# A change to a kernel

A Trainium2 kernel in raw Bass for eight cores. Each change is traced through the code before it is run; then its result is given, and at the end why.

## The inputs

From the reference program:

~~~python
kernel_name = 'mk_metaformer_d1_conv_nchw384_898b98'
~~~

The reference program's inputs, by name, type and shape, before any split over the cores:

~~~text
x: float32 [4, 384, 64, 64]
L0_conv_ln_w: float32 [96]
L0_conv_ln_b: float32 [96]
L0_conv_w_qkv: float32 [128, 96]
L0_conv_bn1_g: float32 [128]
L0_conv_bn1_b: float32 [128]
L0_conv_bn1_m: float32 [128]
L0_conv_bn1_v: float32 [128]
L0_conv_w_proj: float32 [384, 384]
L0_conv_bn2_g: float32 [384]
L0_conv_bn2_b: float32 [384]
L0_conv_bn2_m: float32 [384]
L0_conv_bn2_v: float32 [384]
L0_ffn_c_fc_1: float32 [1536, 32]
L0_ffn_c_fc_2: float32 [1, 12]
L0_ffn_c_proj_1: float32 [32, 1536]
L0_ffn_c_proj_2: float32 [12, 1]
~~~

## The kernel

This version passes the check below. Parts that the changes do not touch are left out, as marked.

~~~python
from contextlib import ExitStack
from itertools import chain
import numpy as np
import concourse.bass as bass
from concourse import mybir
F32, F16, BF16 = mybir.dt.float32, mybir.dt.float16, mybir.dt.bfloat16
ALU = mybir.AluOpType
ACT = mybir.ActivationFunctionType
AX = mybir.AxisListType
ds = bass.ds
B, C, H, W = 4, 384, 64, 64
N = H * W
# ... lines 13 to 15 left out
P = 128
PD, QK = 96, 16
QKV = 2 * QK + PD
KT = C // P
CH = 512
NCH = N // CH
NG = OWN // CH
TPC = CH // P
SKIP = C - PD
NT = N // P
DFF, DR, DB = 1536, 32, 12
JT = DFF // P
NSTK = 6 * QK
NROW = NSTK + 3
VP = 2 * PD + 2
# ... lines 31 to 34 left out
RING = 4
LN_IN_EPS, LN_ATTN_EPS, LN_FFN_EPS, BN_EPS = 1e-6, 1e-5, 1e-5, 1e-5
F16_TOP = 2.0 ** 14
SKIP_SCALE = 2.0 ** 9
# ... lines 39 to 41 left out
SCALE = QK ** -0.5
# ... lines 43 to 47 left out
NMX = TPC * NCH
LEAD = 3
SKIP_AT = (1, 3, 4, 7)
assert len(SKIP_AT) == NG
MAX_AT = [2, 0, 3, 3, 2, 2, 0, 3, 3, 3, 1, 0, 3, 3, 2, 2]
MAX_ROWS_AT = 11
FINISH_AT = (3, 5, 8, 13, 14)
LAST_FINISH_AT = (3, 5, 8, 10, 11)
# ... lines 56 to 62 stand in the diff
assert sum(PRODUCTS_AHEAD) + sum(PRODUCTS_AT) == (NG - 1) * TPC * TERMS
DOWN_AFTER, Z_COPY_AFTER, Z_TURN_AFTER, LAST_TURN_AT = 6, 15, 19, (8, 10, 11)
EARLY_TURNS = {0: (0, 0, 5), 1: (0, 1, 4), 2: (0, 2, 5), 3: (1, 0, 4), 4: (1, 1, 5), 5: (1, 2, 4)}
EARLY_PRODUCTS, PRODUCTS_FROM = 6, 6
EARLY_OUT = (8, 9, 11, 12)
NORMALISE_AT, SPLIT_AT = 13, 15
WP_SCALED_AT, WP_HIGH_AT, WP_LOW_AT = (0, 4), (0, 8), (2, 13)
# ... lines 70 to 72 left out
Z_BANK = 3
TILE_BANKS = (4, 5, 7)
TURN_BANK = 6
Z_AT = CH // 2
# ... lines 77 to 90 left out
def build(nc, A):
    ctx = ExitStack()
    with ctx:
        def sb(name, shape, dt=F32):
            return ctx.enter_context(nc.sbuf_tensor(name, shape, dt))
        def sem(name):
            return ctx.enter_context(nc.semaphore(name))
# ... lines 98 to 104 left out
        bias_qkv = sb("bias_qkv", [P, QKV])
        wp_hi = sb("wp_hi", [P, KT, C], F16)
        wp_lo = sb("wp_lo", [P, KT, C], F16)
        wp_raw = sb("wp_raw", [P, KT, C])
        fc_raw = sb("fc_raw", [P, DFF])
        fc1 = sb("fc1", [3 * DR, DFF], F16)
        p1t = sb("p1t", [P, JT, DR])
        p2_row = sb("p2_row", [P, C])
        sum_parts = sb("sum_parts", [P, DR])
        fold = sb("fold", [P, C])
        gelu_scale = sb("gelu_scale", [P, 1])
        binv_row = sb("binv_row", [P, C])
        shift_row = sb("shift_row", [P, C])
# ... lines 118 to 123 left out
        xm_hi = sb("xm_hi", [P, NG * TPC, C], F16)
        xm_lo = sb("xm_lo", [P, NG * TPC, C], F16)
        xtok = sb("xtok", [P, NCH, TPC, C])
        wide = sb("wide", [P, N])
        xch = wide[0:PD, :]
        cent = wide[:, 0:TPC * C].rearrange("p (t c) -> p t c", t=TPC)
        xc = [half_kb.bitcast(F16).rearrange("p (k a n) -> p k a n", k=KT, a=2)
              for half_kb in (wide[:, TPC * C:2 * TPC * C], fc_raw[:, :])]
        zs = wide[:, 3072:3584]
        pool32 = sb("pool32", [P, 8192])
        p32 = pool32[:, 0:RING * UW].rearrange("p (r n) -> p r n", r=RING)
        p_hi = pool32[:, 4096:6144].bitcast(F16).rearrange("p (r n) -> p r n", r=RING)
        p_lo = pool32[:, 6144:8192].bitcast(F16).rearrange("p (r n) -> p r n", r=RING)
        gel = pool32[:, 0:JT * CH].rearrange("p (j n) -> p j n", j=JT)
        spread = pool32[:, JT * CH:JT * CH + TPC * C].rearrange("p (t c) -> p t c", t=TPC)
        skip = sb("skip", [P, 2, TPC, SKIP])
        qkvf = sb("qkvf", [P, 2, TPC, QKV])
        qkf = sb("qkf", [P, 2, TPC, 2 * QK])
        rest = sb("rest", [P, 2, TPC, 2 * QK])
        parts = sb("parts", [P, 2, TPC, 3, 2 * QK], BF16)
        stk = sb("stk", [P, 2, TPC, 2 * P], BF16)
        bst = sb("bst", [P, 2, TPC, 2, 6])
        mv = sb("mv", [P, NCH, TPC, 2, 2])
        var = sb("var", [P, 2, 2, TPC])
# ... lines 148 to 153 stand in the diff
        nms = sb("nms", [P, TPC, 3], BF16)
        acs = sb("acs", [P, TPC, VP])
        attn = sb("attn", [P, TPC, PD])
        rsum = sb("rsum", [P, TPC])
        cst = sb("cst", [P, 2, TPC, 6])
        cmv = sb("cmv", [P, 2, TPC, 2])
        cvar = sb("cvar", [P, 2, TPC])
        crstd = sb("crstd", [P, 2, TPC])
        ur = sb("ur", [P, TPC, DR])
        uf = sb("uf", [P, 2, TPC, DR])
        us = sb("us", [P, 2, TPC, 3 * DR], F16)
        uc = sb("uc", [3 * DR, 2, CH], F16)
        ztok = sb("ztok", [P, 2, TPC, DR])
        raw_qkv = sb("raw_qkv", [P, PD])
        ln = sb("ln", [P, 2 * PD])
        bn1 = sb("bn1", [P, 4])
        bn2 = sb("bn2", [P, 2, KT])
        bvar = sb("bvar", [P, 4])
        binv = sb("binv", [P, 4])
        sc = sb("sc", [P, 16])
        diag = sb("diag", [P, P])
        raw_f = pool32[:, 0:384]
        diag_bn = pool32[:, 384:768].rearrange("p (k n) -> p k n", k=KT)
        bn_mean = pool32[:, 768:1152]
        w1 = pool32[:, 1920:2016]
        junk = pool32[:, 2016:2112]
        diag_top = pool32[0:4, 2112:2116]
        ps = ctx.enter_context(nc.psum_tensor("ps", [P, 8, 512], F32))
# ... lines 182 to 187 stand in the diff
        bn_var_ready = sem("bn_var_ready")
        w1_ready = sem("w1_ready")
        tau_ready = sem("tau_ready")
        tops_ready = sem("tops_ready")
        row_copied = sem("row_copied")
        wp_scaled = sem("wp_scaled")
        wp_high = sem("wp_high")
        fc_high = sem("fc_high")
        shift_step = sem("shift_step")
        mean_scaled = sem("mean_scaled")
# ... lines 198 to 201 left out
        qkv_loaded = sem("qkv_loaded")
        fc_ready = sem("fc_ready")
        x_arrived = [sem(f"x_arrived{j}") for j in range(NCH)]
# ... lines 205 to 208 left out
        a_skip = sem("a_skip")
        qkv_ready = sem("qkv_ready")
        qkv_scaled = sem("qkv_scaled")
        qk_biased = sem("qk_biased")
        qk_split = sem("qk_split")
        q_stacked = sem("q_stacked")
        k_stacked = sem("k_stacked")
        stk_turned = sem("stk_turned")
        stk_copied = sem("stk_copied")
        skip_f = sem("skip_f")
# ... lines 219 to 223 left out
        exp_done = sem("exp_done")
        high_act = sem("high_act")
        high_dve = sem("high_dve")
        low_dve = sem("low_dve")
# ... lines 228 to 259 left out
        stored = sem("stored")
        xtok_v = A["xtok"].rearrange("(t p) c -> p t c", p=P)
        out_v = A["out"].rearrange("(t p) c -> p t c", p=P)
        block = ctx.enter_context(nc.Block())
        @block.sync
        def _(sp):
# ... lines 266 to 277 stand in the diff
                if RESULTS_DVE[q]:
                    sp.wait_ge(out_dve, sum(len(r) for r in RESULTS_DVE[:q + 1]))
                sp.dma_start(out_v[:, q * TPC:(q + 1) * TPC, :], xtok[:, q, :, :]).then_inc(stored, 16)
            dve_before, pool_before = (sum(len(r) for r in of[:NG - 1]) for of in (RESULTS_DVE, RESULTS_POOL))
            for t in LAST_STORES:
                if t in RESULTS_POOL[-1]:
                    sp.wait_ge(out_pool, pool_before + RESULTS_POOL[-1].index(t) + 1)
                else:
                    sp.wait_ge(out_dve, dve_before + RESULTS_DVE[-1].index(t) + 1)
                sp.dma_start(out_v[:, (NG - 1) * TPC + t, :], xtok[:, NG - 1, t, :]).then_inc(stored, 16)
            sp.wait_ge(stored, 16 * (NG - 1 + TPC))
        @block.tensor
        def _(pe):
# ... lines 291 to 295 left out
            def set_up_scales():
# ... lines 297 to 299 left out
                mm(ps[0:PD, SET_UP_BANK, 0:1], ident[:, 2 * QK:], sc[:, 3:4], start=True, stop=True)
# ... lines 301 to 304 left out
            def qkv_products(j):
                pe.wait_ge(x_arrived[j], 32)
                if j >= 2:
                    pe.wait_ge(qkv_scaled, j - 1)
                for t in range(TPC):
                    last = mm(ps[:, j % 2, t * QKV:(t + 1) * QKV], xch[:, j * CH + t * P:j * CH + (t + 1) * P], w_qkv[:, :],
                              start=True, stop=True)
                last.then_inc(qkv_ready, 1)
            def turn_stacks(j):
                pe.wait_ge(k_stacked, j + 1)
                if j < NG:
                    pe.wait_ge(q_stacked, j + 1)
# ... lines 317 to 319 left out
                for t in range(TPC):
                    last = pe.transpose(bk[0:NROW, t * P:(t + 1) * P], stk[:, j % 2, t, 0:NROW], ident_b[:, :])
                    if j < NG:
                        last = pe.transpose(bk[0:NSTK, CH + t * P:CH + (t + 1) * P], stk[:, j % 2, t, P:P + NSTK],
                                            ident_b[:, :])
                last.then_inc(stk_turned, 1)
            def max_tile(gq, g, idx):
                t, c = divmod(idx, NCH)
# ... lines 328 to 337 left out
            def max_rows(gq):
                pe.wait_ge(mx_free, gq * MXC + NMX + 1)
                pe.wait_ge(nm_step, (gq + 1) * 6)
                for t in range(TPC):
                    last = pe.transpose(bank16(4, BF16)[0:3, t * P:(t + 1) * P], nms[:, t, :], ident_b[:, :])
                last.then_inc(mx_ready, 1)
            def scores(gq, g, i):
# ... lines 345 to 348 left out
                for h in range(KPU):
                    kt = KPU * i + h
                    last = mm(ps[:, 2 * (i % 2) + h, :], ks[0:NROW, kt * P:(kt + 1) * P], qs[0:NROW, ds(g * CH, CH)],
                              start=True, stop=True)
                last.then_inc(st_ready, 1)
            def values(gq, i, between=None):
                if i in POOL_LOW:
                    pe.wait_ge(low_pool, (gq + 1) * len(POOL_LOW) + (POOL_LOW.index(i) + 1))
                else:
                    pe.wait_ge(low_dve, (gq + 1) * len(DVE_LOW) + (DVE_LOW.index(i) + 1))
                if i == 0 and gq >= 1:
                    pe.wait_ge(acs_ready, gq * 2)
                for h in range(KPU):
# ... lines 362 to 364 left out
                    for t in range(TPC):
# ... lines 366 to 369 left out
                        last = mm(acc[:, 0:PD + 1], p_lo[:, i % RING, at:at + P], vs[:, kt, 0:PD + 1],
                                  start=False, stop=(kt == NT - 1), skip_group_check=True)
                last.then_inc(pv_done, 1)
# ... lines 373 to 399 left out
            def turn_input(q, k, bank):
# ... lines 401 to 409 left out
                for part, src in ((0, xm_hi), (1, xm_lo)):
                    for t in range(TPC):
                        last = pe.transpose(bk[:, part * CH + t * P:part * CH + (t + 1) * P],
                                            src[:, q * TPC + t, k * P:(k + 1) * P], ident_h[:, :])
                last.then_inc(xt_ready, 1)
            def project(q):
                terms = [(part, k, w) for k in range(KT) for part, w in ((0, wp_hi), (0, wp_lo), (1, wp_hi))]
                for t in range(TPC):
                    bk = ps[:, tile_bank(q, t), 0:C]
                    for n, (part, k, w) in enumerate(terms):
# ... lines 420 to 431 left out
                        last = mm(bk, xc[q % 2][:, k, part, t * P:(t + 1) * P], w[:, k, :], start=(n == 0), stop=(n == TERMS - 1))
                        if n == TERMS - 1:
                            last.then_inc(y_ready, 1)
                        yield
            def turn_u(q):
# ... lines 437 to 439 left out
                for t in range(TPC):
                    last = pe.transpose(bank16(u_bank(q), F16)[0:3 * DR, t * P:(t + 1) * P], us[:, q % 2, t, :], ident_h[:, :])
                last.then_inc(ut_ready, 1)
            def up(q, j):
                n = q * JT + j
# ... lines 445 to 452 left out
            def down(q, r):
                pe.wait_ge(g_ready, q * JT + 4 * r + 4 + len(UP_BANKS))
                if r == 0 and q >= 1:
                    pe.wait_ge(z_copied, q)
                for c in range(4):
                    last = mm(ps[c * DR:(c + 1) * DR, Z_BANK, :], p1t[:, 4 * r + c, :], gel[:, 4 * r + c, :],
                              start=(r == 0), stop=(r == JT // 4 - 1), tile_position=(0, c * DR))
                last.then_inc(down_done, 1)
            def turn_z(q):
# ... lines 462 to 464 left out
                for t in range(TPC):
                    last = mm(ps[:, TURN_BANK, Z_AT + t * DR:Z_AT + (t + 1) * DR], zs[:, t * P:(t + 1) * P], sum_parts[:, :],
                              start=True, stop=True)
                last.then_inc(zt_ready, 1)
            def phase_c():
                products = chain(*(project(q) for q in range(1, NG)))
                for n in range(NG * JT + Z_TURN_AFTER - JT + 1):
                    q, j = divmod(n, JT)
# ... lines 473 to 478 left out
                    if n in LAST_TURN_AT:
                        turn_input(NG - 1, LAST_TURN_AT.index(n), TURN_BANK)
# ... lines 481 to 484 left out
                    if step == 0 and 0 <= done < NG * JT // 4:
                        down(*divmod(done, JT // 4))
                    if n >= Z_TURN_AFTER and (n - Z_TURN_AFTER) % JT == 0:
                        turn_z((n - Z_TURN_AFTER) // JT)
            def phase_b():
                pe.wait_ge(v_lo, NCH)
# ... lines 491 to 494 left out
                        max_tile(1, 1, idx)
                for g in range(NG):
                    group(g, g, min(2, NG - 1 - g))
            set_up_qkv()
            pe.wait_ge(w_qkv_ready, 1)
            qkv_products(0)
# ... lines 501 to 509 stand in the diff
                first_max_chunk(j)
            phase_b()
            phase_c()
# ... lines 513 to 536 stand in the diff
                s = j % 2
                act.wait_ge(qkv_ready, j + 1)
                act.wait_ge(a_rstd, j + 1)
                if j >= 2:
                    act.wait_ge(v_lo, j - 1)
                    act.wait_ge(qk_biased, 2 * (j - 1))
                for t in range(TPC):
                    last = act.activation(qkvf[:, s, t, :], ps[:, j % 2, t * QKV:(t + 1) * QKV], ACT.Copy,
                                          scale=rstd[:, j, 1, t:t + 1])
                last.then_inc(qkv_scaled, 1)
                act.wait_ge(qkv_scaled, j + 1)
# ... lines 548 to 554 stand in the diff
                    last = act.activation(skip[:, s, t, :], xtok[:, j, t, PD:C], ACT.Relu,
                                          bias=skip_b[:, s, t:t + 1], scale=skip_s[:, s, t:t + 1])
                last.then_inc(skip_f, 1)
                act.wait_ge(skip_f, j + 1)
                act.activation(xm_hi[:, ds(j * TPC, TPC), PD:C], skip[:, s, :, :], ACT.Copy).then_inc(skip_hi, 1)
            def stack_k(j):
                s = j % 2
                act.wait_ge(qk_split, 3 * (j + 1))
                if j >= 2:
                    act.wait_ge(stk_turned, j - 1)
                for lo, n in ((0, 3), (3, 2), (5, 1)):
# ... lines 566 to 571 stand in the diff
                last = act.activation(ks[0:NROW, ds(j * CH, CH)], src[0:NROW, 0:CH], ACT.Copy)
                if j < NG:
                    last = act.activation(qs[0:NSTK, ds(j * CH, CH)], src[0:NSTK, CH:2 * CH], ACT.Copy)
                last.then_inc(stk_copied, 1)
            def exponentials(gq, i):
                n = gq * NU + i
                scores = ps[:, 2 * (i % 2):2 * (i % 2) + 2, :]
# ... lines 579 to 584 left out
                if j in POOL_LOW:
                    act.wait_ge(low_pool, (gq + (1 if i >= RING else 0)) * len(POOL_LOW) + (POOL_LOW.index(j) + 1))
                else:
                    act.wait_ge(low_dve, (gq + (1 if i >= RING else 0)) * len(DVE_LOW) + (DVE_LOW.index(j) + 1))
                act.activation(p32[:, i % RING, :].rearrange("p (h n) -> p h n", h=KPU), scores, ACT.Exp,
                               scale=SCALE).then_inc(exp_done, 1)
            def group(g):
                for i in range(NU):
                    exponentials(g, i)
                    if (g, i) == WP_HIGH_AT:
                        act.wait_ge(wp_scaled, 1)
                        act.activation(wp_hi[:, :, :], wp_raw[:, :, :], ACT.Copy, scale=top[:, 5:6]).then_inc(wp_high, 1)
                    if (g, i) == FC_HIGH_AT:
                        act.activation(fc1[:, :], fc_raw[0:3 * DR, :], ACT.Copy, scale=top[0:3 * DR, 7:8]).then_inc(fc_high, 1)
            def gelu(q, j):
                n = q * JT + j
                act.wait_ge(h_ready, n + 1)
                if q >= 1 and j % 4 == 0:
                    act.wait_ge(down_done, (q - 1) * (JT // 4) + j // 4 + 1)
                act.activation(gel[:, j, :], ps[:, UP_BANKS[n % len(UP_BANKS)], :], ACT.Gelu, scale=gelu_scale[:, 0:1]).then_inc(g_ready, 1)
            def copy_z(q):
                act.wait_ge(down_done, (q + 1) * (JT // 4))
                if q >= 1:
                    act.wait_ge(zt_ready, q)
                act.activation(zs[:, :], ps[:, Z_BANK, :], ACT.Copy).then_inc(z_copied, 1)
            def copy_turned(q, k, bank):
                act.wait_ge(xt_ready, q * KT + k + 1)
                act.activation(xc[q % 2][:, k, :, :].rearrange("p a n -> p (a n)"), bank16(bank, F16),
                               ACT.Copy).then_inc(xt_copied, 1)
            def phase_c():
                for k in range(KT):
                    copy_turned(2, k, UP_BANKS[k])
                for n in range(NG * JT + Z_COPY_AFTER - JT + 1):
                    q, j = divmod(n, JT)
                    if q < NG:
                        gelu(q, j)
                    if n in LAST_TURN_AT:
                        copy_turned(NG - 1, LAST_TURN_AT.index(n), TURN_BANK)
                    if n >= Z_COPY_AFTER and (n - Z_COPY_AFTER) % JT == 0:
                        copy_z((n - Z_COPY_AFTER) // JT)
            def copy_row():
                act.wait_ge(set_pe, 2)
                act.activation(binv_row[:, :], ps[:, ROW_BANK, 0:C], ACT.Copy).then_inc(row_copied, 1)
            act.wait_ge(set_dve, 1)
            act.activation(table[:, :], ones[:, 0:1], ACT.Exp)
# ... lines 630 to 635 stand in the diff
                if j == NCH - 3:
# ... lines 637 to 643 stand in the diff
                group(g)
            act.activation(table[:, :], ones[:, 0:1], ACT.Gelu)
            phase_c()
        @block.vector
        def _(v):
            v.sem_inc(mx_free, 2)
            v.sem_inc(low_dve, len(DVE_LOW))
# ... lines 651 to 661 left out
            link(v.memset(stk[:, :, :, NSTK:NROW], 1.0))
            link(v.memset(vs[:, :, PD:PD + 1], 1.0))
            def center_qkv():
                v.wait_ge(qkv_loaded, 16 * N_QKV_LOADS)
                link(v.tensor_scalar(bvar[:, 0:1], bn1[:, 3:4], BN_EPS, None, ALU.add))
                v.sem_inc(bn_var_ready, 1)
                v.tensor_tensor(w1, raw_qkv[:, :], ln[:, 0:PD], ALU.mult)
                link(v.tensor_tensor(junk, raw_qkv[:, :], ln[:, PD:], ALU.mult))
                v.tensor_reduce(sc[:, 1:2], w1, AX.X, ALU.add)
                link(v.tensor_reduce(sc[:, 0:1], junk, AX.X, ALU.add))
                v.tensor_scalar(sc[:, 1:2], sc[:, 1:2], 1.0 / PD, None, ALU.mult)
# ... lines 673 to 675 left out
            def set_up_qkv():
                v.wait_ge(set_pool, 1)
                link(v.tensor_tensor(binv[:, 0:1], binv[:, 0:1], bn1[:, 0:1], ALU.mult))
                v.scalar_tensor_tensor(sc[:, 10:11], sc[:, 0:1], binv[:, 0:1], bn1[:, 1:2], ALU.mult, ALU.add)
                link(v.tensor_scalar(sc[:, 11:12], sc[:, 2:3], binv[:, 0:1], float(PD), ALU.mult, ALU.mult))
                link(v.tensor_reduce(sc[:, 3:4], sc[:, 10:12], AX.X, ALU.add, apply_absolute_value=True))
                link(v.tensor_scalar(sc[:, 3:4], sc[:, 3:4], TINY, 1.0 / F16_TOP, ALU.max, ALU.mult))
                link(v.memset(sc[0:2 * QK, 3:4], 1.0))
                link(v.reciprocal(sc[:, 5:6], sc[:, 3:4]))
                v.tensor_tensor(sc[:, 6:7], sc[:, 10:11], sc[:, 5:6], ALU.mult)
                link(v.tensor_scalar(w1, w1, binv[:, 0:1], sc[:, 5:6], ALU.mult, ALU.mult))
                link(v.tensor_scalar(diag[:, :], ident[:, :], sc[:, 6:7], None, ALU.mult))
                v.sem_inc(w1_ready, 1)
                moments(0)
                v.wait_ge(set_pe, 1)
                link(v.tensor_copy(w_qkv[:, :], ps[0:PD, SET_UP_BANK, 0:P]))
                v.sem_inc(w_qkv_ready, 1)
                input_variance(0)
# ... lines 694 to 700 stand in the diff
                                apply_absolute_value=True)
                v.tensor_reduce(tops[:, 1:2], raw_f, AX.X, ALU.max, apply_absolute_value=True)
                link(v.tensor_copy(tops[:, 3:4], sc[:, 3:4]))
                link(v.memset(tops[0:2 * QK, 3:4], 1.0 / SKIP_SCALE))
                v.wait_ge(set_pool, 2)
                link(v.tensor_tensor(binv[:, 1:4], binv[:, 1:4], bn2[:, 0, :], ALU.mult))
                v.tensor_reduce(tops[:, 2:3], binv[:, 1:4], AX.X, ALU.max, apply_absolute_value=True)
                for k in range(KT):
                    last = v.tensor_scalar(diag_bn[:, k, :], ident[:, :], binv[:, 1 + k:2 + k], None, ALU.mult)
                link(last)
                v.sem_inc(tau_ready, 1)
            def set_up_tops():
                link(v.memset(col_scale[:, :], 1.0 / SKIP_SCALE))
                v.wait_ge(set_pe, 2)
                link(v.tensor_copy(col_scale[0:PD, 0:1], ps[0:PD, SET_UP_BANK, 0:1]))
                link(v.tensor_reduce(sc[0:4, 13:14], ps[0:4, SET_UP_BANK, 8:8 + P], AX.X, ALU.max))
                link(v.tensor_scalar(diag_top, ident[0:4, 0:4], sc[0:4, 13:14], None, ALU.mult))
                v.sem_inc(tops_ready, 1)
            def set_up_bounds():
                v.wait_ge(set_pe, 3)
                link(v.tensor_copy(top[:, 0:4], ps[:, SET_UP_BANK, 256:260]))
                link(v.tensor_scalar(top[:, 4:5], top[:, 0:1], top[:, 2:3], top[:, 3:4], ALU.mult, ALU.mult))
                v.tensor_scalar(top[:, 4:5], top[:, 4:5], TINY, 1.0 / W_TOP, ALU.max, ALU.mult)
                link(v.tensor_scalar(top[:, 6:7], top[:, 1:2], TINY, 1.0 / F16_TOP, ALU.max, ALU.mult))
                v.reciprocal(top[:, 5:6], top[:, 4:5])
                link(v.reciprocal(top[:, 7:8], top[:, 6:7]))
                v.sem_inc(set_up, 1)
            def late_set_up(at):
                if at == WP_SCALED_AT:
                    for k in range(KT):
                        last = v.scalar_tensor_tensor(wp_raw[:, k, :], wp_raw[:, k, :], col_scale[:, k:k + 1], binv_row[:, :],
                                                      ALU.mult, ALU.mult)
                    last.then_inc(wp_scaled, 1)
                if at == WP_LOW_AT:
                    v.wait_ge(wp_high, 1)
                    v.scalar_tensor_tensor(wp_lo[:, :, :], wp_raw[:, :, :], top[:, 5:6], wp_hi[:, :, :],
                                           ALU.mult, ALU.subtract).then_inc(wp_ready, 1)
                if at == FC_LOW_AT:
                    v.wait_ge(fc_high, 1)
                    v.scalar_tensor_tensor(fc1[DR:2 * DR, :], fc_raw[DR:2 * DR, :], top[DR:2 * DR, 7:8], fc1[DR:2 * DR, :],
                                           ALU.mult, ALU.subtract).then_inc(wp_ready, 1)
                if at == FOLD_AT:
                    link(v.tensor_reduce(sc[:, 7:8], fold[:, :], AX.X, ALU.max, apply_absolute_value=True))
                    link(v.tensor_scalar(sc[:, 8:9], sc[:, 7:8], TINY, 1.0 / U_SCALE, ALU.max, ALU.mult))
                    link(v.reciprocal(sc[:, 9:10], sc[:, 8:9]))
                    link(v.tensor_scalar(fold[:, :], fold[:, :], sc[:, 9:10], None, ALU.mult))
                    v.tensor_tensor(gelu_scale[:, :], top[:, 6:7], sc[:, 8:9], ALU.mult).then_inc(wp_ready, 1)
                if at == SHIFT_AT:
                    v.wait_ge(shift_step, 1)
                    v.wait_ge(skip_f, 1)
                    v.tensor_tensor(xtok[:, 0, :, :], xtok[:, 0, :, :],
                                    shift_row[:, :].unsqueeze(1).to_broadcast([P, TPC, C]), ALU.add).then_inc(residual_ready, 1)
            def sums(j):
# ... lines 754 to 757 left out
                for t in range(TPC):
                    v.bn_stats(bst[:, s, t, 0, :], xtok[:, j, t, 0:PD])
                    last = v.bn_stats(bst[:, s, t, 1, :], xtok[:, j, t, PD:C])
                last.then_inc(a_stat, 1)
            def moments(j):
# ... lines 763 to 765 left out
                for t in range(TPC):
                    v.bn_aggr(mv[:, j, t, 0, :], bst[:, s, t, :, :].rearrange("p a n -> p (a n)"))
                    last = v.bn_aggr(mv[:, j, t, 1, :], bst[:, s, t, 0, :])
                last.then_inc(a_stat, 1)
            def input_variance(j):
                v.wait_ge(a_stat, j * 2 + 2)
                if j >= 2:
                    v.wait_ge(a_rstd, j - 1)
                v.tensor_scalar(var[:, j % 2, 0, :], mv[:, j, :, 0, 1], LN_IN_EPS, None, ALU.add).then_inc(a_eps, 1)
            def attention_variance(j):
# ... lines 776 to 811 stand in the diff
                v.tensor_reduce(mxp[:, t, c:c + 1], ps[:, 4 + idx % 2, :], AX.X, ALU.max).then_inc(mx_free, 1)
            def first_max(c, t):
                v.wait_ge(mx_ready, c * TPC + t + 1)
                v.tensor_reduce(mxp[:, t, c:c + 1], ps[:, first_max_bank(c, t), :], AX.X, ALU.max).then_inc(mx_free, 1)
            def max_parts(gq):
                v.wait_ge(mx_free, gq * MXC + NMX + 2)
                v.tensor_reduce(nmr[:, :], mxp[:, :, :], AX.X, ALU.max, negate=True).then_inc(nm_step, 1)
                v.wait_ge(nm_step, gq * 6 + 1)
                v.tensor_scalar(nm[:, :], nmr[:, :], EXP_SHIFT, None, ALU.add).then_inc(nm_step, 1)
# ... lines 821 to 831 left out
            def high_low(gq, i):
# ... lines 833 to 837 left out
                if i in DVE_LOW:
                    if i in DVE_HIGH:
                        v.wait_ge(high_dve, gq * len(DVE_HIGH) + (DVE_HIGH.index(i) + 1))
                    else:
                        v.wait_ge(high_act, gq * len(ACT_HIGH) + (ACT_HIGH.index(i) + 1))
# ... lines 843 to 845 left out
            def take_accumulators(gq):
                v.wait_ge(pv_done, (gq + 1) * NU + RING)
                for h in range(2):
                    v.tensor_copy(acs[:, 2 * h:2 * h + 2, 0:VN],
                                  ps[:, 6 + h, 0:2 * VP].rearrange("p (t n) -> p t n", t=2)[:, :, 0:VN]
                                  ).then_inc(acs_ready, 1)
            def finish_group(gq, g, step):
                at = ds(g * TPC, TPC)
                if step == 0:
                    v.wait_ge(acs_ready, (gq + 1) * 2)
                    v.reciprocal(rsum[:, :], acs[:, :, PD]).then_inc(post, 1)
                    v.tensor_tensor(attn[:, :, :], acs[:, :, 0:PD], acs[:, :, PD + 1:VN], ALU.add).then_inc(post, 1)
                if step == 1:
                    v.wait_ge(post, gq * 6 + 2)
                    v.tensor_tensor(attn[:, :, :], attn[:, :, :],
                                    rsum[:, :].unsqueeze(2).to_broadcast([P, TPC, PD]), ALU.mult).then_inc(post, 1)
                if step == 2:
                    v.wait_ge(post, gq * 6 + 3)
                    v.tensor_tensor(attn[:, :, :], attn[:, :, :],
                                    bias_qkv[:, 2 * QK:].unsqueeze(1).to_broadcast([P, TPC, PD]), ALU.add).then_inc(post, 1)
# ... lines 866 to 872 left out
            def group(gq, g, first, left):
                for i in range(NU):
# ... lines 875 to 890 left out
                    if i in finish_at and not first:
                        finish_group(gq - 1, g - 1, finish_at.index(i))
# ... lines 893 to 895 left out
                    if left == 0 and i in EARLY_OUT:
                        residual(0, EARLY_OUT.index(i))
# ... lines 898 to 905 left out
            def residual(q, t):
# ... lines 907 to 909 left out
                v.scalar_tensor_tensor(xtok[:, q, t, :], ps[:, tile_bank(q, t), 0:C], top[:, 4:5],
                                       xtok[:, q, t, :], ALU.mult, ALU.add).then_inc(x1_ready, 1)
# ... lines 912 to 921 left out
            def fold_tile(q, t):
                v.wait_ge(c_moments, q * TPC + t + 1)
                v.scalar_tensor_tensor(cent[:, t, :], xtok[:, q, t, :], cmv[:, q % 2, t, 0:1], fold[:, :],
                                       ALU.subtract, ALU.mult).then_inc(centred, 1)
                v.wait_ge(centred, q * TPC + t + 1)
                v.tensor_reduce(ur[:, t, :], cent[:, t, :].rearrange("p (a b) -> p a b", b=DB), AX.X,
                                ALU.add).then_inc(folded, 1)
            def normalise(q):
                tile_moments(q, TPC - 1)
                v.wait_ge(c_moments, (q + 1) * TPC)
                v.tensor_scalar(cvar[:, q % 2, :], cmv[:, q % 2, :, 1], LN_FFN_EPS, None, ALU.add).then_inc(c_var, 1)
                fold_tile(q, TPC - 1)
            def split_u(q):
# ... lines 935 to 937 left out
                v.tensor_tensor(uf[:, s, :, :], ur[:, :, :],
                                crstd[:, s, :].unsqueeze(2).to_broadcast([P, TPC, DR]), ALU.mult).then_inc(u_split, 1)
                v.wait_ge(u_split, q * 4 + 1)
                v.tensor_copy(us[:, s, :, 0:DR], uf[:, s, :, :]).then_inc(u_split, 1)
                v.tensor_copy(us[:, s, :, DR:2 * DR], uf[:, s, :, :]).then_inc(u_split, 1)
                v.wait_ge(u_split, q * 4 + 2)
                v.tensor_tensor(us[:, s, :, 2 * DR:3 * DR], uf[:, s, :, :], us[:, s, :, 0:DR],
                                ALU.subtract).then_inc(u_split, 1)
            def copy_u(q):
                v.wait_ge(ut_ready, q + 1)
                v.tensor_copy(uc[:, q % 2, :], bank16(u_bank(q), F16)[0:3 * DR, 0:CH]).then_inc(ut_copied, 1)
            def copy_zt(q):
# ... lines 950 to 952 left out
                v.tensor_copy(ztok[:, q % 2, :, :].rearrange("p t a -> p (t a)"),
                              ps[:, TURN_BANK, Z_AT:Z_AT + TPC * DR]).then_inc(zt_copied, 1)
            def results(q):
# ... lines 956 to 961 left out
                for n in range(len(tiles) + 1):
                    if n < len(tiles):
                        v.tensor_tensor(cent[:, tiles[n], :].rearrange("p (a b) -> p a b", b=DB),
                                        p2_row[:, :].rearrange("p (a b) -> p a b", b=DB),
                                        ztok[:, q % 2, tiles[n], :].unsqueeze(2).to_broadcast([P, DR, DB]),
                                        ALU.mult).then_inc(spread_dve, 1)
                    if 1 <= n:
                        t = tiles[n - 1]
                        v.wait_ge(spread_dve, before + n)
                        v.tensor_tensor(xtok[:, q, t, :], cent[:, t, :], xtok[:, q, t, :], ALU.add).then_inc(out_dve, 1)
# ... lines 972 to 997 left out
            center_qkv()
            sums(0)
            set_up_qkv()
            sums(1)
            set_up_identities()
            moments(1)
# ... lines 1004 to 1019 stand in the diff
                    if j >= 1:
                        first_max(j - 1, t)
                    if j + 2 < NCH and t == 0:
# ... lines 1023 to 1033 stand in the diff
            phase_b()
            phase_c()
        @block.gpsimd
        def _(g):
            g.sem_inc(low_pool, len(POOL_LOW))
            def root(out, of, powers):
                return g.tensor_tensor(out, of, powers, ALU.pow)
            def rstd_a(j):
# ... lines 1042 to 1047 stand in the diff
                g.tensor_tensor(rest[:, s, :, :], qkf[:, s, :, :], parts[:, s, :, 0, :], ALU.subtract).then_inc(qk_split, 1)
                g.wait_ge(qk_split, 3 * j + 1)
                g.tensor_copy(parts[:, s, :, 1, :], rest[:, s, :, :]).then_inc(qk_split, 1)
                g.wait_ge(qk_split, 3 * j + 2)
                g.tensor_tensor(parts[:, s, :, 2, :], rest[:, s, :, :], parts[:, s, :, 1, :], ALU.subtract).then_inc(qk_split, 1)
            def low_v(j):
                tiles = ds(j * TPC, TPC)
                g.wait_ge(v_hi, j + 1)
                g.tensor_tensor(vs[:, tiles, PD + 1:VN], qkvf[:, j % 2, :, 2 * QK:], vs[:, tiles, 0:PD],
                                ALU.subtract).then_inc(v_lo, 1)
            def low_skip(j):
                tiles = ds(j * TPC, TPC)
                g.wait_ge(skip_hi, j + 1)
                g.tensor_tensor(xm_lo[:, tiles, PD:C], skip[:, j % 2, :, :], xm_hi[:, tiles, PD:C],
                                ALU.subtract).then_inc(skip_lo, 1)
            def shift_residual(q):
                g.wait_ge(shift_step, 1)
                g.wait_ge(skip_f, q + 1)
                g.tensor_tensor(xtok[:, q, :, :], xtok[:, q, :, :],
                                shift_row[:, :].unsqueeze(1).to_broadcast([P, TPC, C]), ALU.add).then_inc(residual_ready, 1)
            def results(q):
# ... lines 1069 to 1072 left out
                for t in RESULTS_POOL[q]:
                    g.tensor_tensor(spread[:, t, :].rearrange("p (a b) -> p a b", b=DB), p2_row[:, :].rearrange("p (a b) -> p a b", b=DB),
                                    ztok[:, q % 2, t, :].unsqueeze(2).to_broadcast([P, DR, DB]), ALU.mult).then_inc(spread_pool, 1)
                for n, t in enumerate(RESULTS_POOL[q]):
                    g.wait_ge(spread_pool, before + n + 1)
                    g.tensor_tensor(xtok[:, q, t, :], spread[:, t, :], xtok[:, q, t, :], ALU.add).then_inc(out_pool, 1)
# ... lines 1079 to 1081 left out
            def low_parts(gq):
                for i in POOL_LOW:
                    if i in DVE_HIGH:
                        g.wait_ge(high_dve, gq * len(DVE_HIGH) + (DVE_HIGH.index(i) + 1))
                    else:
                        g.wait_ge(high_act, gq * len(ACT_HIGH) + (ACT_HIGH.index(i) + 1))
                    g.wait_ge(exp_done, gq * NU + i + 3)
                    g.tensor_tensor(p_lo[:, i % RING, :], p32[:, i % RING, :], p_hi[:, i % RING, :],
                                    ALU.subtract).then_inc(low_pool, 1)
            g.wait_ge(bn_var_ready, 1)
            root(binv[:, 0:1], bvar[:, 0:1], expo[:, 0:1]).then_inc(set_pool, 1)
            rstd_a(0)
# ... lines 1094 to 1102 stand in the diff
                    low_v(NCH - 1)
                if j + 2 < NCH:
# ... lines 1105 to 1115 stand in the diff
            for q in range(NG):
                if SKIP_AT[q] == NCH - 1:
                    low_skip(q)
            for gq in range(NG):
                low_parts(gq)
            rstd_c(0, 0)
            for q in range(1, NG):
# ... lines 1123 to 1129 left out
_WEIGHTS = {"L0_conv_ln_w": "ln_w", "L0_conv_ln_b": "ln_b", "L0_conv_w_qkv": "w_qkv",
            "L0_conv_bn1_g": "bn1_g", "L0_conv_bn1_b": "bn1_b", "L0_conv_bn1_m": "bn1_m", "L0_conv_bn1_v": "bn1_v",
            "L0_conv_w_proj": "w_proj", "L0_conv_bn2_g": "bn2_g", "L0_conv_bn2_b": "bn2_b", "L0_conv_bn2_m": "bn2_m",
            "L0_conv_bn2_v": "bn2_v", "L0_ffn_c_fc_1": "c_fc_1", "L0_ffn_c_fc_2": "c_fc_2",
            "L0_ffn_c_proj_1": "c_proj_1", "L0_ffn_c_proj_2": "c_proj_2"}
def shape_constants():
    return {"ident": np.eye(P, dtype=np.float32), "sum_parts": np.tile(np.eye(DR, dtype=np.float32), (P // DR, 1))}
def kernel(**inputs):
# ... lines 1138 to 1140 left out
    shared["w_proj_t"] = np.ascontiguousarray(shared.pop("w_proj").T)
    shared["fc1_t"] = np.ascontiguousarray(shared["c_fc_1"].T)
    shared["proj1_t"] = np.ascontiguousarray(shared.pop("c_proj_1").T)
    shared["c2_row"] = np.concatenate([shared.pop("c_fc_2").reshape(DB)] * DR)
    shared["p2_row"] = np.concatenate([shared.pop("c_proj_2").reshape(DB)] * DR)
# ... lines 1146 to 1148 left out
    x = np.asarray(inputs["x"]).reshape(B, C, N)
    in_maps = []
    for core in range(CORES):
# ... lines 1152 to 1158 left out
    aps["out"] = nc.dram_tensor("out_0", (OWN, C), F32, kind="ExternalOutput").ap()
    build(nc, aps)
    r = run_bass_kernel_spmd(nc, in_maps, core_ids=list(range(CORES)))
    out = np.empty((B, C, N), np.float32)
    for core in range(CORES):
        image, half = divmod(core, SHARES)
        out[image, :, half * OWN:(half + 1) * OWN] = r.results[core]["out_0"].T
    return out.reshape(B, C, H, W)
~~~

## The check

Each version is built for the chip and then run in the instruction-level simulator with its race detector on. The run must end, and the outputs must be finite and agree with the reference within bounds. A version can fail by a data race, a semaphore race, a deadlock, NaN or inf, wrong values, a read of memory that it has not written, or a refusal by the build. The simulator fills memory that was never written with NaN and refuses most reads of bytes that still belong to an earlier tile. The race detector takes semaphore waits and drains, with what follows from them, as order. Queue order serves between TensorE's matmuls and transposes, except in the row-tile case below; on another engine it does not order a compute instruction's write after an earlier compute instruction's read, whatever the distance. It also counts as data races, when nothing orders them, two engines on one PSUM bank and 32-partition quadrant, reads included; two matmuls from different row tiles of one tiling mode into one bank and quadrant; and two Pool instructions in which different Q7 cores both read or both write the same 16 partitions, the cores being counted from each operand's start partition. A wait on an engine's compute instruction covers its earlier compute instructions. Most reads of SBUF or PSUM bytes last written under another tensor's name are refused, padding included.

## Change 1, to the kernel above

~~~diff
--- before.py
+++ after.py
@@ -56,7 +56,8 @@
 assert len(FINISH_AT) == TPC + 1
 MAX_EARLY = sum(MAX_AT[MAX_ROWS_AT:])
 assert sum(MAX_AT) == NMX
-N_QKV_LOADS, N_LOADS = 4, 14
+N_QKV_LOADS, N_SCALE_LOADS, N_LOADS = 4, 4, 14
+SCALES_AT, TOPS_AT, BOUNDS_AT = 5, 6, 7
 TERMS = 3 * KT
 PRODUCTS_AHEAD = (6, 6, 6, 0)
 PRODUCTS_AT = [5] * 6 + [2] * 2 + [5, 5, 4, 3] + [2] * 6 + [3] * 6 + [3] * 3
@@ -148,6 +149,7 @@
         rstd = sb("rstd", [P, NCH, 2, TPC])
         skip_s = sb("skip_s", [P, 2, TPC])
         skip_b = sb("skip_b", [P, 2, TPC])
+        skip_m = sb("skip_m", [P, 2, TPC])
         mxp = sb("mxp", [P, TPC, NCH])
         nm = sb("nm", [P, TPC])
         nmr = sb("nmr", [P, TPC])
@@ -182,6 +184,7 @@
         def bank16(b, dt):
             return ps[:, b, :].bitcast(dt)
         w_loaded = sem("w_loaded")
+        scales_loaded = sem("scales_loaded")
         set_dve = sem("set_dve")
         set_pe = sem("set_pe")
         set_pool = sem("set_pool")
@@ -266,12 +269,28 @@
             sp.dma_start(raw_qkv[:, :], A["w_qkv"]).then_inc(qkv_loaded, 16)
             sp.dma_start(ln[:, :], A["ln"].partition_broadcast(P)).then_inc(qkv_loaded, 16)
             for j in range(NCH):
-                if j == 1:
-                    sp.wait_ge(qkv_loaded, 16 * N_QKV_LOADS)
-                if j == 3:
-                    sp.wait_ge(w_loaded, 16 * N_LOADS)
                 sp.dma_start(xch[:, ds(j * CH, CH)], A["x"][:, ds(j * CH, CH)]).then_inc(x_arrived[j], 16)
                 sp.dma_start(xtok[:, j, :, :], xtok_v[:, j * TPC:(j + 1) * TPC, :]).then_inc(x_arrived[j], 16)
+            scale_loads = [
+                (bn2[:, 0, :], A["bn2_g"].rearrange("(k p) -> p k", p=P)),
+                (bn2[:, 1, :], A["bn2_v"].rearrange("(k p) -> p k", p=P)),
+                (raw_f, A["c_fc_1"].rearrange("(p j) a -> p (j a)", p=P)),
+                (wp_raw[:, :, :], A["w_proj_t"].rearrange("(k p) o -> p k o", p=P)),
+            ]
+            loads = [
+                (bn_mean, A["bn2_m"].partition_broadcast(P)), (shift_row[:, :], A["bn2_b"].partition_broadcast(P)),
+                (sum_parts[:, :], A["sum_parts"]), (p2_row[:, :], A["p2_row"].partition_broadcast(P)),
+                (fold[:, :], A["c2_row"].partition_broadcast(P)),
+                (fc_raw[0:DR, :], A["fc1_t"]), (fc_raw[DR:2 * DR, :], A["fc1_t"]), (fc_raw[2 * DR:3 * DR, :], A["fc1_t"]),
+                (p1t[:, 0:JT // 2, :], A["proj1_t"][0:DFF // 2].rearrange("(j p) a -> p j a", p=P)),
+                (p1t[:, JT // 2:, :], A["proj1_t"][DFF // 2:].rearrange("(j p) a -> p j a", p=P)),
+            ]
+            assert (len(scale_loads), len(scale_loads) + len(loads)) == (N_SCALE_LOADS, N_LOADS)
+            with nc.allow_non_contiguous_dma(reason="small vectors, once"):
+                for dst, src in scale_loads:
+                    sp.dma_start(dst, src).then_inc(scales_loaded, 16)
+                for dst, src in loads:
+                    sp.dma_start(dst, src).then_inc(w_loaded, 16)
             for q in range(NG - 1):
                 if RESULTS_POOL[q]:
                     sp.wait_ge(out_pool, sum(len(r) for r in RESULTS_POOL[:q + 1]))
@@ -501,9 +520,9 @@
             qkv_products(1)
             for j in range(NCH):
                 turn_stacks(j)
-                if j == 1:
+                if j == SCALES_AT + 1:
                     set_up_scales()
-                if j == 3:
+                if j == TOPS_AT + 1:
                     set_up_tops()
                 if j + 2 < NCH:
                     qkv_products(j + 2)
@@ -513,24 +532,10 @@
         @block.scalar
         def _(act):
             qkv_loads = [(bn1[:, :], A["bn1"]), (ident[:, :], A["ident"])]
-            loads = [
-                (bn2[:, 0, :], A["bn2_g"].rearrange("(k p) -> p k", p=P)),
-                (bn2[:, 1, :], A["bn2_v"].rearrange("(k p) -> p k", p=P)),
-                (wp_raw[:, :, :], A["w_proj_t"].rearrange("(k p) o -> p k o", p=P)),
-                (raw_f, A["c_fc_1"].rearrange("(p j) a -> p (j a)", p=P)),
-                (bn_mean, A["bn2_m"].partition_broadcast(P)), (shift_row[:, :], A["bn2_b"].partition_broadcast(P)),
-                (sum_parts[:, :], A["sum_parts"]), (p2_row[:, :], A["p2_row"].partition_broadcast(P)),
-                (fold[:, :], A["c2_row"].partition_broadcast(P)),
-                (fc_raw[0:DR, :], A["fc1_t"]), (fc_raw[DR:2 * DR, :], A["fc1_t"]), (fc_raw[2 * DR:3 * DR, :], A["fc1_t"]),
-                (p1t[:, 0:JT // 2, :], A["proj1_t"][0:DFF // 2].rearrange("(j p) a -> p j a", p=P)),
-                (p1t[:, JT // 2:, :], A["proj1_t"][DFF // 2:].rearrange("(j p) a -> p j a", p=P)),
-            ]
-            assert (len(qkv_loads) + 2, len(loads)) == (N_QKV_LOADS, N_LOADS)
+            assert len(qkv_loads) + 2 == N_QKV_LOADS
             with nc.allow_non_contiguous_dma(reason="small vectors, once"):
                 for dst, src in qkv_loads:
                     act.dma_start(dst, src).then_inc(qkv_loaded, 16)
-                for dst, src in loads:
-                    act.dma_start(dst, src).then_inc(w_loaded, 16)
             act.sem_inc(exp_done, 2)
             act.sem_inc(g_ready, len(UP_BANKS))
             def scale_qkv(j):
@@ -548,7 +553,7 @@
                 act.activation(vs[:, ds(j * TPC, TPC), 0:PD], qkvf[:, s, :, 2 * QK:], ACT.Copy).then_inc(v_hi, 1)
             def skip_values(j):
                 s = j % 2
-                act.wait_ge(a_skip, 2 * (j + 1))
+                act.wait_ge(a_skip, 3 * (j + 1))
                 if j >= 2:
                     act.wait_ge(skip_lo, j - 1)
                 for t in range(TPC):
@@ -566,6 +571,12 @@
                     last = act.activation(stk[:, s, :, lo * QK:(lo + n) * QK].rearrange("p t (l c) -> p t l c", l=n),
                                           parts[:, s, :, 0:n, QK:2 * QK], ACT.Copy)
                 last.then_inc(k_stacked, 1)
+            def stack_q(j):
+                s = j % 2
+                for part, (lo, n) in enumerate(((0, 3), (3, 2), (5, 1))):
+                    last = act.activation(stk[:, s, :, P + lo * QK:P + (lo + n) * QK].rearrange("p t (l c) -> p t l c", l=n),
+                                          parts[:, s, :, part:part + 1, 0:QK].to_broadcast([P, TPC, n, QK]), ACT.Copy)
+                last.then_inc(q_stacked, 1)
             def copy_stacks(j):
                 act.wait_ge(stk_turned, j + 1)
                 src = bank16(2, BF16)
@@ -630,6 +641,8 @@
             scale_qkv(0)
             for j in range(NCH):
                 stack_k(j)
+                if j < NG:
+                    stack_q(j)
                 if j + 1 < NCH - 1:
                     scale_qkv(j + 1)
                 copy_stacks(j)
@@ -637,7 +650,7 @@
                     scale_qkv(NCH - 1)
                 if j in SKIP_AT:
                     skip_values(SKIP_AT.index(j))
-                if j == 2:
+                if j == SCALES_AT + 1:
                     copy_row()
             act.wait_ge(set_up, 1)
             for g in range(NG):
@@ -694,7 +707,7 @@
                 attention_variance(0)
                 link(v.tensor_copy(bias_qkv[:, :], ps[:, ROW_BANK, 0:P]))
             def set_up_scales():
-                v.wait_ge(w_loaded, 16 * N_LOADS)
+                v.wait_ge(scales_loaded, 16 * N_SCALE_LOADS)
                 link(v.tensor_scalar(bvar[:, 1:4], bn2[:, 1, :], BN_EPS, None, ALU.add))
                 v.sem_inc(bn_var_ready, 1)
                 v.tensor_reduce(tops[:, 0:1], wp_raw[:, :, :].rearrange("p k n -> p (k n)"), AX.X, ALU.max,
@@ -776,36 +789,6 @@
                 v.wait_ge(a_eps, j + 1)
                 v.scalar_tensor_tensor(var[:, j % 2, 1, :], var[:, j % 2, 0, :], LN_ATTN_EPS, mv[:, j, :, 1, 1],
                                        ALU.mult, ALU.add).then_inc(a_var, 1)
-            def bias_qk(j):
-                s = j % 2
-                v.wait_ge(qkv_scaled, j + 1)
-                if j >= 2:
-                    v.wait_ge(qk_split, 3 * (j - 1))
-                    v.wait_ge(k_stacked, j - 1)
-                    if j - 2 < NG:
-                        v.wait_ge(q_stacked, j - 1)
-                v.tensor_tensor(qkf[:, s, :, :], qkvf[:, s, :, 0:2 * QK],
-                                bias_qkv[:, 0:2 * QK].unsqueeze(1).to_broadcast([P, TPC, 2 * QK]),
-                                ALU.add).then_inc(qk_biased, 1)
-                v.wait_ge(qk_biased, 2 * j + 1)
-                v.tensor_copy(parts[:, s, :, 0, :], qkf[:, s, :, :]).then_inc(qk_biased, 1)
-            def skip_scales(j):
-                s = j % 2
-                if j >= 2:
-                    v.wait_ge(skip_f, j - 1)
-                v.tensor_scalar(skip_s[:, s, :], rstd[:, j, 0, :], SKIP_SCALE, None, ALU.mult).then_inc(a_skip, 1)
-                v.wait_ge(a_skip, j * 2 + 1)
-                v.scalar_tensor_tensor(skip_b[:, s, :], mv[:, j, :, 0, 0], -1.0, skip_s[:, s, :],
-                                       ALU.mult, ALU.mult).then_inc(a_skip, 1)
-            def stack_q(j):
-                s = j % 2
-                v.wait_ge(qk_split, 3 * (j + 1))
-                if j >= 2:
-                    v.wait_ge(stk_turned, j - 1)
-                for part, (lo, n) in enumerate(((0, 3), (3, 2), (5, 1))):
-                    last = v.tensor_copy(stk[:, s, :, P + lo * QK:P + (lo + n) * QK].rearrange("p t (l c) -> p t l c", l=n),
-                                         parts[:, s, :, part:part + 1, 0:QK].to_broadcast([P, TPC, n, QK]))
-                last.then_inc(q_stacked, 1)
             def max_tile(gq, idx):
                 t, c = divmod(idx, NCH)
                 v.wait_ge(mx_ready, gq * (NMX + 1) + idx + 1)
@@ -1004,16 +987,8 @@
             input_variance(1)
             attention_variance(1)
             for j in range(NCH):
-                if j < NCH - 1:
-                    bias_qk(j)
-                if j == NCH - 2:
-                    bias_qk(NCH - 1)
                 if j + 2 < NCH:
                     sums(j + 2)
-                if j in SKIP_AT:
-                    skip_scales(SKIP_AT.index(j))
-                if j < NG:
-                    stack_q(j)
                 if j + 2 < NCH:
                     moments(j + 2)
                 for t in range(TPC):
@@ -1023,11 +998,11 @@
                         input_variance(j + 2)
                     if j + 2 < NCH and t == 1:
                         attention_variance(j + 2)
-                if j == 0:
+                if j == SCALES_AT:
                     set_up_scales()
-                if j == 2:
+                if j == TOPS_AT:
                     set_up_tops()
-                if j == 3:
+                if j == BOUNDS_AT:
                     set_up_bounds()
             for t in range(TPC):
                 first_max(NCH - 1, t)
@@ -1042,6 +1017,26 @@
                 g.wait_ge(a_var, j + 1)
                 root(rstd[:, j, :, :].rearrange("p a t -> p (a t)"), var[:, j % 2, :, :].rearrange("p a t -> p (a t)"),
                      expo[:, :]).then_inc(a_rstd, 1)
+            def bias_qk(j):
+                s = j % 2
+                g.wait_ge(qkv_scaled, j + 1)
+                if j >= 2:
+                    g.wait_ge(k_stacked, j - 1)
+                    if j - 2 < NG:
+                        g.wait_ge(q_stacked, j - 1)
+                g.tensor_tensor(qkf[:, s, :, :], qkvf[:, s, :, 0:2 * QK],
+                                bias_qkv[:, 0:2 * QK].unsqueeze(1).to_broadcast([P, TPC, 2 * QK]),
+                                ALU.add).then_inc(qk_biased, 1)
+                g.wait_ge(qk_biased, 2 * j + 1)
+                g.tensor_copy(parts[:, s, :, 0, :], qkf[:, s, :, :]).then_inc(qk_biased, 1)
+            def skip_scales(j):
+                s = j % 2
+                if j >= 2:
+                    g.wait_ge(skip_f, j - 1)
+                g.tensor_scalar(skip_s[:, s, :], rstd[:, j, 0, :], SKIP_SCALE, None, ALU.mult).then_inc(a_skip, 1)
+                g.tensor_scalar(skip_m[:, s, :], mv[:, j, :, 0, 0], -1.0, None, ALU.mult).then_inc(a_skip, 1)
+                g.wait_ge(a_skip, j * 3 + 2)
+                g.tensor_tensor(skip_b[:, s, :], skip_m[:, s, :], skip_s[:, s, :], ALU.mult).then_inc(a_skip, 1)
             def split_qk(j):
                 s = j % 2
                 g.wait_ge(qk_biased, 2 * (j + 1))
@@ -1094,9 +1089,13 @@
             rstd_a(1)
             for j in range(NCH):
                 if j < NCH - 1:
+                    bias_qk(j)
                     split_qk(j)
                 if j == NCH - 2:
+                    bias_qk(NCH - 1)
                     split_qk(NCH - 1)
+                if j in SKIP_AT:
+                    skip_scales(SKIP_AT.index(j))
                 if j < NCH - 1:
                     low_v(j)
                 if j == NCH - 2:
@@ -1105,11 +1104,12 @@
                     rstd_a(j + 2)
                 if j - 1 in SKIP_AT:
                     low_skip(SKIP_AT.index(j - 1))
-                if j == 0:
+                if j == SCALES_AT:
                     g.wait_ge(bn_var_ready, 2)
                     root(binv[:, 1:4], bvar[:, 1:4], expo[:, 0:3]).then_inc(set_pool, 1)
-                if j == 3:
+                if j == NCH - 1:
                     g.wait_ge(row_copied, 1)
+                    g.wait_ge(w_loaded, 16 * (N_LOADS - N_SCALE_LOADS))
                     g.tensor_tensor(bn_mean, bn_mean, binv_row[:, :], ALU.mult).then_inc(mean_scaled, 1)
                     g.wait_ge(mean_scaled, 1)
                     g.tensor_tensor(shift_row[:, :], shift_row[:, :], bn_mean, ALU.subtract).then_inc(shift_step, 1)
~~~

### Trace

1. The diff, hunk by hunk.
 - Constants: `N_SCALE_LOADS` 4 and `N_LOADS` 14; `SCALES_AT, TOPS_AT, BOUNDS_AT = 5, 6, 7`.
 - New SBUF tensor `skip_m`, [P, 2, TPC] fp32, 32 bytes per partition; new semaphore `scales_loaded`.
 - SP: the `qkv_loaded` and `w_loaded` waits go; 4 loads on `scales_loaded` and 10 on `w_loaded` follow the x loads.
 - PE: `set_up_scales` moves from j=1 to 6, `set_up_tops` from 3 to 7.
 - ACT: the weight loads leave; `skip_values` waits `3 * (j + 1)`; `stack_q` arrives; `copy_row` moves from 2 to 6.
 - DVE: `bias_qk`, `skip_scales`, `stack_q` leave; set-up steps move to j=5, 6, 7.
 - Pool: `bias_qk` and `skip_scales` arrive; the `binv` root moves to j=5, the `bn_mean`/`shift_row` work from j=3 to j=7 with a `w_loaded` wait of 160.

2. Load counts. `scale_loads` holds 4 entries and `loads` holds 10, so the assert gets (4, 14). DVE waits `scales_loaded` 64, the full count. Pool waits 16 * 10 = 160, also full. The Trainium skill's page on DMA says only the full increment shows that all data landed; both waits meet that.

3. `bias_qk` on Pool. Does anything order its read of `bias_qkv` after the DVE copy? The copy stands right after `attention_variance(0)`. Pool ran `rstd_a(1)` first, with `g.wait_ge(a_var, j + 1)`, value 2, posted by `attention_variance(1)` later on DVE. A wait on an engine's compute instruction covers its earlier compute instructions, so this closes.

4. The dropped `qk_split` wait. For j=2, slot 0: `qkf` was last read by the first instruction of `split_qk(0)`, and Pool itself then passed `g.wait_ge(qk_split, 1)`. `parts` and `rest` were last used by the third instruction; `bias_qk(2)` waits `k_stacked` 1, and ACT posted that after `act.wait_ge(qk_split, 3)`. `q_stacked` 1 covers the new ACT reader. For j=7, slot 1, `k_stacked` 6 follows `qk_split` 18. Closed. ACT's overwrite of `qkvf` still waits `qk_biased` 2(j-1), which Pool now posts.

5. `skip_scales` on Pool. The call at j=1 reads `rstd[:, 0]`; `bias_qk(1)` just waited `qkv_scaled` 2, which ACT posts after `a_rstd` 2. The call at j=7 reads `rstd[:, 3]`, long covered. Per call `a_skip` rises by 3: the third operation waits 3j+2, ACT waits 3(j+1). Slot reuse waits `skip_f` j-1, posted after ACT waited for all three. `tensor_scalar`, `tensor_copy` and `tensor_tensor` here touch SBUF only, so Pool's lack of PSUM access does not matter. Each operand covers the same 128 partitions.

6. `stack_q` on ACT. It follows `stack_k(j)`, whose waits on `qk_split` 3(j+1) and `stk_turned` j-1 precede it on the same engine. It writes columns from P on, disjoint from the k half. `q_stacked` goes on its last instruction. Closed.

7. Is there a deadlock at the moved set-up? At Pool j=5, `bn_var_ready` 2 comes from DVE j=5 after `first_max(4, t)`; PE reaches chunk 4 with Pool's j=4 work. DVE then needs `set_pool` 2, which Pool posts after `rstd_a(7)`; DVE supplied `a_var` 8 at t=1. PE j=6 needs `tau_ready` and `k_stacked` 7; the latter needs `split_qk(6)` at Pool j=6. That same trip holds `bias_qk(7)`, needing `qkv_scaled` 8: ACT j=5 runs `scale_qkv(7)` with `a_rstd` 8, `v_lo` 6, `qk_biased` 12, all available. ACT j=6 `copy_row` needs `set_pe` 2 from PE j=6. DVE j=6 posts `tops_ready`, PE j=7 answers, DVE j=7 posts `set_up`. No cycle appears in the printed lines. The set-up bank and the first-max banks are in lines left out.

8. The late `bn_mean` work. `bn_mean = pool32[:, 768:1152]`, and `p32` is `pool32[:, 0:RING * UW]`. The Exp writes KPU·CH scores; scores take two banks of 512, so a slot is 1024 columns: slot 0 is 0..1023, slot 1 is 1024..2047. `bn_mean` therefore overlaps both: 768..1023 and 1024..1151. Who orders Pool's accesses before `exponentials(0, 0)`?
 Pool at j=7 issues `g.wait_ge(row_copied, 1)`, the `w_loaded` wait, the in-place `bn_mean` multiply, and the `shift_row` subtract that reads `bn_mean`, posting `shift_step`.

9. ACT's paths to that Exp. `act.wait_ge(set_up, 1)` comes from DVE j=7, which depends on PE and the `scales_loaded` group, not on Pool's j=7 tail. `skip_values(3)` waits `a_skip` 12; Pool posts it earlier in trip 7, before the `bn_mean` work. PE's phase B waits `v_lo` 8, posted in Pool trip 6. The score rows need `nm_step` and `mx_free`, made by DVE. The slot guard for i=0 uses `(gq + 0) * len(DVE_LOW) + index + 1` at gq=0, at most `len(DVE_LOW)`, which `v.sem_inc(low_dve, len(DVE_LOW))` met at the start; `low_pool` is pre-incremented likewise.
 `shift_step` is waited for in `shift_residual` and in DVE's `SHIFT_AT`; whatever that point is, no printed line makes it precede the first Exp. Six lines of `exponentials` are left out, and no printed line shows a wait there that orders this Pool work before that Exp.

10. What used to close it. With the work at j=3, Pool later ran `split_qk` and `low_v` for j=4 and up, and ACT and PE wait for `qk_split` and `v_lo`, which covered it. At j=7 nothing of Pool's that ACT or PE awaits before the first Exp follows it. The `bn_mean` load itself is in the same position: only Pool now awaits `w_loaded`, whereas DVE formerly did.

11. Other readers of the `w_loaded` group. `fc_raw`, `fold` and the rest are read in phase B or later; Pool's `low_pool` increments from `low_parts` follow its `w_loaded` wait and can carry that order on. The exact points are partly in lines left out. `raw_f` and `diag_bn` are finished before `set_up`, so those overlaps with `p32` close.

12. Weighing. The moved Pool and ACT work is ordered, counts agree and no cycle shows. The unordered pair is Pool's read and write of `pool32` 768..1151, with its DMA, against ACT's Exp writes to `p32` slots 0 and 1. The race detector works from semaphore order, so it would report this whatever the timing; a data race is forecast.

Verdict before the run: it fails with a data race (chance of passing: 9 in 100).

### Result

The version failed with a data race.

~~~text
RaceCondition: Single-core race (core 0)
WRITE(pool32) without proper synchronization with prior op READ(pool32) which is Pool instruction #80, but this WRITE is only synchronized with Pool instructions through #78.
Prior Instruction I-4105 :  PL TensorTensor wait:S[mean_scaled]>=1 out=[dt.float32@shift_row_set:[[384, 128], [1, 384]]] in=[dt.float32@shift_row_set:[[384, 128], [1, 384]], dt.float32@pool32_set+768:[[8192, 128], [1, 384]]] op=AluOpType.subtract  update:S[shift_step]++1
Current Instruction I-2504 : ACT Activation wait:S[low_dve]>=3 out=[dt.float32@pool32_set:[[8192, 128], [1, 1024]]] in=[dt.float32@ps_set:[[4096, 128], [1, 1024]], 0, 0.25, 0] func=ActivationFunctionType.Exp  update:S[exp_done]++1
~~~

## Trying a fix

Steps 8 to 10 found this: Pool #80 is the `shift_row` subtract reading `pool32` 768..1151; the Exp writes 0..1023, ordered only through #78. The moved `j == NCH - 1` block set it off. ACT needs `shift_step` 1, which also covers the multiply and `w_loaded` 160.

~~~diff
--- before.py
+++ after.py
@@ -654,4 +654,5 @@
                     copy_row()
             act.wait_ge(set_up, 1)
+            act.wait_ge(shift_step, 1)
             for g in range(NG):
                 group(g)
~~~

The one wait precedes every Exp and orders the Pool accesses and the `bn_mean` load. Pool's `row_copied` comes from ACT j=6, so no cycle appears, and `shift_step` reaches 1. ACT's `fc_raw` read is covered too. The remaining risk is a later reader of the `w_loaded` group, such as `fold` on DVE, whose place rests on left-out lines; `exp_done` likely carries the order there. Chance of passing: 86 in 100.

The patched version passed the check.

The run confirms that the one wait closes the race; it was not run on a chip. It cures the fault and keeps the whole change, but gives up the overlap of Pool's `bn_mean` tail with ACT's first exponentials of scores. "precedes every Exp" is false: `act.activation(table[:, :], ones[:, 0:1], ACT.Exp)` comes earlier, off `pool32`. The order for `fold` was a guess at left-out lines; the pass shows it held.

## Why change 1 failed

Where two views of one buffer share bytes and one of two accesses is a write, the later access must be ordered after the earlier one. The check's race detector takes waits and drains, with what follows from them, as that order; for compute instructions queue order serves only between TensorE's, except across row tiles, and here the two accesses are on Pool and ACT. At j = 3, later Pool increments that ACT and PE await, such as `qk_split` and `v_lo`, covered the work; at j = 7 none that they await before the first Exp of scores comes after it.

The results on a chip could be wrong too: the Trainium skill's architecture page says engines run in parallel and synchronise only through semaphores, so a late Pool could subtract exponentials in place of means. How likely that is was not run.

The trace in hindsight. The forecast was right, and by the true cause. Steps 8 to 10 decided it, and they hold.

Step 9 rested on six left-out lines of `exponentials`; the result settles that they hold no wait covering the subtract. Steps 7 and 11 leaned on left-out lines for the banks and later readers. The patched version passes with the set-up moves untouched, and with no printed wait on `w_loaded` besides Pool's. Whether the later readers would be ordered without the added `shift_step` wait was not run.

To carry over. When set-up work on a view of a shared buffer moves later, check that some increment of a compute instruction or an explicit drain still comes on or after the work's last access on its engine and is awaited, directly or through other engines, before the next write of those bytes, and before the next read where the work writes them.
